# A change to a kernel

A Trainium2 kernel in Tile for eight cores. Each change is traced through the code before it is run; then its result is given, and at the end why.

## The reference

~~~python
import numpy as np
import jax
import jax.numpy as jnp
def _softmax(x, axis=-1):
    return jax.nn.softmax(x, axis=axis)
def _gelu(x):
    return jax.nn.gelu(x, approximate=True)
def _silu(x):
    return jax.nn.silu(x)
def _sigmoid(x):
    return jax.nn.sigmoid(x)
def _layernorm(x, axis=-1, eps=1e-05):
    m = jnp.mean(x, axis=axis, keepdims=True)
    v = jnp.var(x, axis=axis, keepdims=True)
    return (x - m) / jnp.sqrt(v + eps)
def _scatter_add(tgt, idx, src, axis=0):
    return tgt.at[idx].add(src)
def _segment_sum(src, seg, n):
    return jax.ops.segment_sum(src, seg, n)
kernel_name = 'mk_seq_postln_d1_jaxref_r8_eb6085'
def setup_float32(seed: int=0):
    np.random.seed(seed)
    _w = jnp.asarray
    def _L0_attn_setup():
        import jax, jax.numpy as jnp
        import numpy as np
        MAX_DIST = 8
        GUIDANCE_WEIGHT = 0.4
        EPS_MAG = 1e-06
        EPS_COS = 1e-08
        EPS_WSUM = 1e-08
        key = jax.random.key(0)
        k1, k2 = jax.random.split(key)
        embeddings = jax.random.normal(k1, (4, 256, 128), dtype=jnp.float32)
        guidance_trajectories = jax.random.normal(k2, (64, 128), dtype=jnp.float32)
        return {'embeddings': embeddings, 'guidance_trajectories': guidance_trajectories}
    _L0_attn_in = _L0_attn_setup()
    def _L0_ffn_setup():
        import jax, jax.numpy as jnp
        import numpy as np
        B, S, D, F, E = (4, 256, 128, 512, 8)
        LN_EPS = 1e-05
        key = jax.random.key(0)
        ks = jax.random.split(key, 6)
        sc = 0.02
        return {'x': jax.random.normal(ks[0], (B, S, D), dtype=jnp.float32), 'Wr': jax.random.normal(ks[1], (D, E), dtype=jnp.float32) * sc, 'br': jnp.zeros((E,), jnp.float32), 'ln_g': jnp.ones((D,), jnp.float32), 'ln_b': jnp.zeros((D,), jnp.float32), 'W1': jax.random.normal(ks[2], (E, D, F), dtype=jnp.float32) * sc, 'b1': jnp.zeros((E, F), jnp.float32), 'W2': jax.random.normal(ks[3], (E, F, D), dtype=jnp.float32) * sc, 'b2': jnp.zeros((E, D), jnp.float32)}
    _L0_ffn_in = _L0_ffn_setup()
    _d = {'L0_attn_embeddings': _L0_attn_in['embeddings'], 'L0_attn_guidance_trajectories': _L0_attn_in['guidance_trajectories'], 'L0_ffn_Wr': _L0_ffn_in['Wr'], 'L0_ffn_br': _L0_ffn_in['br'], 'L0_ffn_ln_g': _L0_ffn_in['ln_g'], 'L0_ffn_ln_b': _L0_ffn_in['ln_b'], 'L0_ffn_W1': _L0_ffn_in['W1'], 'L0_ffn_b1': _L0_ffn_in['b1'], 'L0_ffn_W2': _L0_ffn_in['W2'], 'L0_ffn_b2': _L0_ffn_in['b2']}
    _x0 = _d['L0_attn_embeddings']
    _d['L0_attn_embeddings'] = jax.random.normal(jax.random.fold_in(jax.random.key(0), 1), (16, 256, 128), dtype=_x0.dtype)
    del _x0
    return _d
def reference_float32(L0_attn_embeddings, L0_attn_guidance_trajectories, L0_ffn_Wr, L0_ffn_br, L0_ffn_ln_g, L0_ffn_ln_b, L0_ffn_W1, L0_ffn_b1, L0_ffn_W2, L0_ffn_b2):
    def _L0_attn_ref(embeddings, guidance_trajectories):
        import jax, jax.numpy as jnp
        import numpy as np
        MAX_DIST = 8
        GUIDANCE_WEIGHT = 0.4
        EPS_MAG = 1e-06
        EPS_COS = 1e-08
        EPS_WSUM = 1e-08
        B, S, D = embeddings.shape
        W = min(MAX_DIST, S - 1)
        diffs = embeddings[:, 1:, :] - embeddings[:, :-1, :]
        pos = jnp.arange(S)[:, None]
        k = jnp.arange(W)[None, :]
        idx = pos - W + k
        valid = (idx >= 0) & (pos >= 1)
        windows = diffs[:, jnp.clip(idx, 0, S - 2), :]
        w = jnp.minimum(pos, W)
        j = k - (W - w)
        lin = jnp.where(w > 1, 0.1 + 0.9 * j / jnp.maximum(w - 1, 1), 0.1)
        pos_weights = jnp.where(valid, lin, 0.0).astype(embeddings.dtype)
        mag = jnp.linalg.norm(windows, axis=-1, keepdims=True)
        is_valid_mag = mag > EPS_MAG
        normed = jnp.where(is_valid_mag, windows / jnp.where(is_valid_mag, mag, 1.0), 0.0)
        mag_weights = jnp.tanh(mag * 2.0)
        combined = pos_weights[None, :, :, None] * mag_weights
        g_norm = jnp.linalg.norm(guidance_trajectories, axis=-1)
        a_norm = jnp.linalg.norm(normed, axis=-1)
        dots = jnp.einsum('bswd,gd->bswg', normed, guidance_trajectories)
        sims = dots / (jnp.maximum(a_norm, EPS_COS)[..., None] * jnp.maximum(g_norm, EPS_COS))
        g_weights = jax.nn.softmax(sims * 2.0, axis=-1)
        influence = jnp.einsum('bswg,gd->bswd', g_weights, guidance_trajectories)
        blended = (1.0 - GUIDANCE_WEIGHT) * normed + GUIDANCE_WEIGHT * influence
        weight_sum = jnp.maximum(combined.sum(axis=2), EPS_WSUM)
        trajectories = (blended * combined).sum(axis=2) / weight_sum
        return trajectories
    def _L0_ffn_ref(x, Wr, br, ln_g, ln_b, W1, b1, W2, b2):
        import jax, jax.numpy as jnp
        import numpy as np
        B, S, D, F, E = (4, 256, 128, 512, 8)
        LN_EPS = 1e-05
        tokens_shape = x.shape[:-1]
        xt = x.reshape(-1, x.shape[-1])
        router_logits = xt @ Wr + br
        router_probs = jax.nn.softmax(router_logits, axis=-1)
        gates = jnp.max(router_probs, axis=-1, keepdims=True)
        idx = jnp.argmax(router_probs, axis=-1)
        onehot = jax.nn.one_hot(idx, E, dtype=xt.dtype)
        mu = jnp.mean(xt, axis=-1, keepdims=True)
        var = jnp.mean(jnp.square(xt - mu), axis=-1, keepdims=True)
        xn = (xt - mu) * jax.lax.rsqrt(var + LN_EPS) * ln_g + ln_b
        h = jnp.einsum('te,td,edf->tf', onehot, xn, W1) + b1[idx]
        h = jax.nn.relu(h)
        y = jnp.einsum('te,tf,efd->td', onehot, h, W2) + b2[idx]
        y = y * gates
        return y.reshape(tokens_shape + (y.shape[-1],))
    x = L0_attn_embeddings
    x = _layernorm(x + _L0_attn_ref(x, L0_attn_guidance_trajectories), axis=-1)
    x = _layernorm(x + _L0_ffn_ref(x, L0_ffn_Wr, L0_ffn_br, L0_ffn_ln_g, L0_ffn_ln_b, L0_ffn_W1, L0_ffn_b1, L0_ffn_W2, L0_ffn_b2), axis=-1)
    return x
_drawn_inputs = setup_float32
def setup_float32(seed=0):
    import zlib
    import numpy as np
    out = dict(_drawn_inputs(seed))
    spreads = {'L0_ffn_br': (0.0, 0.376),
     'L0_ffn_ln_g': (1.0, 0.6),
     'L0_ffn_ln_b': (0.0, 0.8),
     'L0_ffn_b1': (0.0, 0.8),
     'L0_ffn_b2': (0.0, 0.463)}
    factors = {'L0_ffn_Wr': 2.717, 'L0_ffn_W1': 4.831, 'L0_ffn_W2': 3.854}
    for name, (base, spread) in spreads.items():
        noise = np.random.default_rng([zlib.crc32(name.encode()), seed]).standard_normal(out[name].shape)
        drawn = base * np.exp(spread * noise) if base else spread * noise
        out[name] = jnp.asarray(drawn.astype(out[name].dtype))
    for name, factor in factors.items():
        out[name] = (out[name] * factor).astype(out[name].dtype)
    return out
def setup_inputs():
    return {k: jnp.asarray(v).astype(jnp.bfloat16) for k, v in setup_float32(0).items()}
def reference(**inputs):
    out = reference_float32(**{k: v.astype(jnp.float32) for k, v in inputs.items()})
    return jax.tree.map(lambda v: v.astype(jnp.bfloat16), out)
~~~

## The kernel

This version passes the check below.

~~~python
import numpy as np
import ml_dtypes
from concourse import mybir
import concourse.bass as bass
from concourse.libnrt import logical_to_physical_core_id, PhysicalAddress, get_dma_mask_from_physical
F32 = mybir.dt.float32
BF = mybir.dt.bfloat16
U32 = mybir.dt.uint32
ACT = mybir.ActivationFunctionType
ALU = mybir.AluOpType
AX = mybir.AxisListType
def input_shard_spec():
    ax = ("core_a", "core_b", "hbm")
    return {"L0_attn_embeddings": (ax, None, None), "L0_ffn_W1": (ax, None, None), "L0_ffn_b1": (ax, None)}
def _consts():
    bf = ml_dtypes.bfloat16
    at = np.zeros((256, 256), np.float32)
    rs = np.ones(256, np.float32)
    for s in range(1, 256):
        w = min(s, 8)
        rs[s] = 10.0 * (w - 1) if w > 1 else 10.0
        for k in range(w):
            at[s - w + k, s] = (w - 1) + 9 * k if w > 1 else 1.0
    a = at.reshape(128, 2, 128, 2).transpose(0, 1, 3, 2).reshape(128, 512).astype(bf)
    cf = (1e-8 * rs.reshape(128, 2)).astype(np.float32)
    cf = np.concatenate([cf, np.arange(128, dtype=np.float32)[:, None], np.zeros((128, 1), np.float32)], 1)
    return a, cf
ORDER = ((0, 3, 4, 5, 2, 1, 6, 7), (0, 3, 4, 1, 5, 2, 6, 7))
UNITS = (
    ((0, 0, "A"), (0, 1, "A"), (3, 0, "A"), (3, 1, "A"), (4, 0, "A"), (4, 1, "A"), (5, 0, "A"), (5, 1, "A"),
     (1, 0, "A"), (1, 1, "A"), (2, 0, "D"), (2, 1, "A"), (6, 0, "A"), (6, 1, "D"), (7, 0, "A"), (7, 1, "A")),
    ((0, 0, "E"), (3, 0, "A"), (0, 1, "E"), (3, 1, "A"), (4, 0, "A"), (4, 1, "A"), (1, 0, "D"), (1, 1, "A"),
     (5, 0, "A"), (5, 1, "D"), (2, 0, "A"), (2, 1, "D"), (6, 0, "A"), (6, 1, "A"), (7, 0, "D"), (7, 1, "A")),
)
HOW = (
    {0: "W", 3: "V", 4: "V", 5: "Q", 1: "V", 2: "Q", 6: "P", 7: "P"},
    {0: "E", 3: "V", 4: "Q", 1: "V", 5: "P", 2: "V", 6: "P", 7: "P"},
)
AHEAD = 3
def kernel(tc, ins, outs):
    nc = tc.nc
    x, g = ins["L0_attn_embeddings"], ins["L0_attn_guidance_trajectories"]
    out = outs[0]
    V, S, T, P = nc.vector, nc.scalar, nc.tensor, nc.gpsimd
    at_np, cf_np = _consts()
    at_d = nc.inline_tensor(at_np, name="at")
    cf_d = nc.inline_tensor(cf_np, name="cf")
    E = mybir.EngineType
    with (
        tc.sbuf_pool(name="k", bufs=1) as k,
        tc.sbuf_pool(name="w", bufs=2) as w,
        tc.sbuf_pool(name="hsp", bufs=6) as hsp,
        tc.sbuf_pool(name="xmp", bufs=16) as xmp,
        tc.psum_pool(name="pa", bufs=6) as pa,
        tc.psum_pool(name="py", bufs=1) as py,
    ):
        gsb = k.tile([64, 128], BF, name="gsb")
        nc.sync.dma_start(out=gsb[:], in_=g[:, :])
        xt = k.tile([128, 2, 2, 128], BF, name="xt")
        nc.sync.dma_start(out=xt[:], in_=x.rearrange("b (p j) d -> p b j d", j=2))
        warm = k.tile([128, 2], F32, name="warm")
        wr = k.tile([128, 8], BF, name="wr")
        nc.sync.dma_start(out=wr[:], in_=ins["L0_ffn_Wr"][:, :])
        lg = k.tile([128, 2], BF, name="lg")
        nc.sync.dma_start(out=lg[:, 0:1], in_=ins["L0_ffn_ln_g"].rearrange("(p o) -> p o", o=1))
        nc.sync.dma_start(out=lg[:, 1:2], in_=ins["L0_ffn_ln_b"].rearrange("(p o) -> p o", o=1))
        w1 = k.tile([128, 512], BF, name="w1")
        nc.sync.dma_start(out=w1[:], in_=ins["L0_ffn_W1"].rearrange("o d f -> d (o f)"))
        b1 = k.tile([1, 512], BF, name="b1")
        nc.sync.dma_start(out=b1[:], in_=ins["L0_ffn_b1"][:, :])
        atb = k.tile([128, 512], BF, name="atb")
        nc.sync.dma_start(out=atb[:], in_=at_d[:])
        cf = k.tile([128, 4], F32, name="cf_sb")
        nc.sync.dma_start(out=cf[:], in_=cf_d[:])
        brb = k.tile([128, 8], BF, name="brb")
        nc.sync.dma_start(out=brb[:], in_=ins["L0_ffn_br"].rearrange("(o e) -> o e", o=1).broadcast_to([128, 8]))
        b2 = k.tile([8, 128], BF, name="b2")
        nc.sync.dma_start(out=b2[:], in_=ins["L0_ffn_b2"][:, :])
        w2 = k.tile([128, 8, 4, 128], BF, name="w2")
        for q in range(2):
            nc.sync.dma_start(out=w2[:, 4 * q:4 * q + 4], in_=ins["L0_ffn_W2"][4 * q:4 * q + 4].rearrange("e (p c) d -> p e c d", c=4))
        at = atb[:].rearrange("p (a j q) -> p a j q", a=2, j=2)
        epsr, iotap = cf[:, 0:2], cf[:, 2:3]
        ones = k.tile([128, 128], BF, name="ones")
        ident_t = k.tile([128, 128], BF, name="ident")
        shift_t = k.tile([128, 128], BF, name="shift")
        nident_t = k.tile([128, 128], BF, name="nident")
        ident, shift, nident = ident_t[:], shift_t[:], nident_t[:]
        mh = k.tile([128, 8], F32, name="mh")
        xTs = k.tile([128, 2, 2, 132], BF, name="xTs")
        xn = k.tile([128, 2, 2, 128], BF, name="xn")
        every = k.tile([128, 2, 8, 256], BF, name="every")
        mine = [k.tile([128, 2, 128], BF, name=f"mine{h}") for h in range(2)]
        junk = k.tile([128, 1024], F32, name="junk")
        gss = k.tile([64, 2], F32, name="gss")
        gn = k.tile([64, 128], BF, name="gn")
        gw = k.tile([128, 2, 72], BF, name="gw")
        gT = k.tile([128, 64], BF, name="gT")
        g4 = k.tile([64, 137], BF, name="g4")
        cw = k.tile([128, 8], F32, name="cw")
        xws = k.tile([128, 2, 2, 8], F32, name="xws")
        brf = k.tile([128, 8], F32, name="brf")
        mm = k.tile([128, 128], BF, name="mm")
        lgf = k.tile([128, 2], F32, name="lgf")
        wp = k.tile([128, 8, 512], BF, name="wp")
        wmine = k.tile([128, 512], BF, name="wmine")
        nrow = k.tile([1, 128], BF, name="nrow")
        yb = [py.tile([128, 2, 128], F32, name=f"yb{h}") for h in range(2)]
        D = [dict() for _ in range(2)]
        def warmup(n, cols=128):
            wm = pa.tile([128, 512], F32, name="wm", tag="A")
            for _ in range(n):
                T.matmul(wm[:, 0:cols], lhsT=ones[:], rhs=(ones[:] if cols == 128 else atb[:, 0:cols]), start=True, stop=True, skip_group_check=True)
        def setup():
            V.memset(ones[:], 1.0)
            V.memset(warm[:], 0.0)
            S.activation(warm[:, 1:2], warm[:, 0:1], ACT.Exp)
            P.affine_select(ident, ones[:], pattern=[[-1, 128]], compare_op=ALU.is_equal, fill=0.0, base=0, channel_multiplier=1)
            P.affine_select(shift, ones[:], pattern=[[-1, 128]], compare_op=ALU.is_equal, fill=0.0, base=-1, channel_multiplier=1)
            P.memset(mh[:], -0.5)
            P.memset(every[:, 1, 1:6, :], 0.0)
            V.tensor_scalar(nident, ident, -1.0, None, ALU.mult)
            V.memset(xTs[:, :, 0, 128:132], 0.0)
            V.memset(xn[:, :, :, 0], 1.0)
            V.memset(g4[:, 128:129], 0.0)
            V.memset(nrow[:], -1.0)
        def gss_():
            V.scalar_tensor_tensor(junk[0:64, 0:128], gsb[:], 1.0, gsb[:], ALU.mult, ALU.mult, accum_out=gss[:, 0:1])
            V.tensor_scalar(gss[:, 0:1], gss[:, 0:1], 1e-16, None, ALU.max)
            P.tensor_tensor(gss[:, 1:2], gss[:, 0:1], mh[0:64, 0:1], ALU.pow)
            V.memset(every[:, 0, 1:6, :], 0.0)
            V.tensor_copy(gw[:, 0, 64:72], wr[:])
            V.tensor_scalar(gw[:, 1, 64:72], wr[:], -1.0, None, ALU.mult)
            V.tensor_scalar(g4[:, 0:128], gsb[:], 0.4, None, ALU.mult)
        def front_pe(h):
            d = D[h]
            d["pd"] = pd = pa.tile([128, 512], F32, name="pd", tag="A")
            d["dif"] = dif = pd[:, 0:256].rearrange("p (j d) -> p j d", j=2)
            T.matmul(dif, lhsT=nident, rhs=xt[:, h], start=True, stop=False, skip_group_check=True)
            for j in range(2):
                T.matmul(dif[:, j], lhsT=(shift if j else ident), rhs=xt[:, h, 1 - j, :], start=False, stop=True, skip_group_check=True)
            d["pt"] = pt = pa.tile([128, 1024], BF, name="pt", tag="A")
            for j in range(2):
                T.transpose(pt[:, 128 * j:128 * j + 128], xt[:, h, j, :], ident)
        def front_ss(h):
            d = D[h]
            dif = d["dif"]
            d["ss"] = ss = w.tile([128, 2], F32, name="ss")
            S.activation(junk[:, 256 * h:256 * h + 128], dif[:, 0], ACT.Square, accum_out=ss[:, 0:1])
            S.activation(junk[:, 256 * h + 128:256 * h + 256], dif[:, 1], ACT.Square, accum_out=ss[:, 1:2])
            V.tensor_copy(xTs[:, h, :, 0:128], d["pt"][:, 0:256].rearrange("p (j q) -> p j q", j=2))
        def front_iv(h):
            d = D[h]
            sc = w.tile([128, 2], F32, name="sc")
            V.tensor_scalar(sc[:], d["ss"][:], 1e-19, None, ALU.max)
            d["iv"] = iv = w.tile([128, 2], F32, name="iv")
            P.tensor_tensor(iv[:], sc[:], mh[:, 0:2], ALU.pow)
        def gprep_a():
            V.tensor_scalar(gn[:], gsb[:], gss[:, 1:2], 2.0, ALU.mult, ALU.mult)
            D[0]["ptg"] = ptg = pa.tile([128, 1024], BF, name="ptg", tag="A")
            T.transpose(ptg[:, 0:64], gn[:], ident[0:64, 0:64])
            T.transpose(ptg[:, 64:128], gsb[:], ident[0:64, 0:64])
        def gprep_b():
            ptg = D[0]["ptg"]
            V.tensor_copy(gw[:, 0, 0:64], ptg[:, 0:64])
            S.mul(gw[:, 1, 0:64], ptg[:, 0:64], -1.0)
            S.copy(gT[:], ptg[:, 64:128])
        def gprep3():
            D[0]["psg"] = psg = pa.tile([128, 512], F32, name="psg", tag="A")
            T.matmul(psg[0:64, 0:8], lhsT=gT[:], rhs=wr[:], start=True, stop=True, skip_group_check=True)
            T.matmul(psg[:, 16:24], lhsT=ones[:], rhs=wr[:], start=True, stop=True, skip_group_check=True)
            for b in range(2):
                for j in range(2):
                    T.matmul(psg[:, 32 + 16 * b + 8 * j:40 + 16 * b + 8 * j], lhsT=xTs[:, b, j, 0:128], rhs=wr[:], start=True, stop=True, skip_group_check=True)
        def gprep4():
            psg = D[0]["psg"]
            V.tensor_scalar(g4[:, 129:137], psg[0:64, 0:8], 0.4, None, ALU.mult)
            V.tensor_scalar(cw[:], psg[:, 16:24], -1.0, None, ALU.mult)
            V.tensor_copy(xws[:].rearrange("p b j e -> p (b j e)"), psg[:, 32:64])
        def mprep():
            V.tensor_scalar(mm[:], ident, lgf[:, 0:1], None, ALU.mult)
            V.tensor_scalar(mm[0:1, :], nrow[:], lgf[0:1, 0:1], None, ALU.mult)
            V.tensor_copy(mm[:, 0:1], lg[:, 1:2])
        def wprep_pe():
            D[0]["pw"] = pw = pa.tile([128, 512], F32, name="pw", tag="A")
            T.matmul(pw[:], lhsT=mm[:], rhs=w1[:], start=True, stop=False)
            T.matmul(pw[:], lhsT=ident[0:1, :], rhs=b1[:], start=False, stop=True)
        def wprep_evac():
            S.copy(wmine[:], D[0]["pw"][:])
        def gather():
            with tc.collective(replica_groups=[list(range(8))], shared_outs=[wp[:]], sems=1) as cc:
                (recv,) = cc.sems
                cc.remote_dma_broadcast_einops(wp[:], wmine[:], remote_sem=recv, repeat="R p f -> S p R f")
                cc.wait_inc(recv, 16, acquire=[wp[:]])
        def attn(h):
            d = D[h]
            dif, pd, ss, iv = d["dif"], d["pd"], d["ss"], d["iv"]
            dw = pd[:, 256:272].rearrange("p (j c) -> p j c", j=2)
            po = pa.tile([128, 512], F32, name="po", tag="A")
            dots = po[:, 0:128].rearrange("p (j c) -> p j c", j=2)
            for j in range(2):
                hi = xTs[:, h, 1, 0:128] if j == 0 else xTs[:, h, 0, 1:129]
                T.matmul(dots[:, j], lhsT=hi, rhs=gw[:, 0, 0:64], start=True, stop=False, skip_group_check=True)
                T.matmul(dots[:, j], lhsT=xTs[:, h, j, 0:128], rhs=gw[:, 1, 0:64], start=False, stop=True, skip_group_check=True)
            for j in range(2):
                hi = xTs[:, h, 1, 0:128] if j == 0 else xTs[:, h, 0, 1:129]
                T.matmul(dw[:, j], lhsT=hi, rhs=gw[:, 0, 64:72], start=True, stop=False, skip_group_check=True)
                T.matmul(dw[:, j], lhsT=xTs[:, h, j, 0:128], rhs=gw[:, 1, 64:72], start=False, stop=True, skip_group_check=True)
            yield
            inv = w.tile([128, 2], F32, name="inv")
            V.scalar_tensor_tensor(inv[:], ss[:], 1e-12, iv[:], ALU.is_gt, ALU.mult)
            mag = w.tile([128, 2], F32, name="mag")
            V.tensor_tensor(mag[:], ss[:], iv[:], ALU.mult)
            nm = w.tile([128, 2], F32, name="nm")
            V.tensor_reduce(nm[:], dots, AX.X, ALU.max, negate=True)
            bi = w.tile([128, 2], F32, name="bi")
            V.tensor_tensor(bi[:], nm[:], inv[:], ALU.mult)
            c = w.tile([128, 2], F32, name="c")
            S.activation(c[:], mag[:], ACT.Tanh, scale=2.0)
            ex = w.tile([128, 2, 64], F32, name="ex")
            den = w.tile([128, 2], F32, name="den")
            for j in range(2):
                S.activation(ex[:, j], dots[:, j], ACT.Exp, bias=bi[:, j:j + 1], scale=inv[:, j:j + 1], accum_out=den[:, j:j + 1])
            yield
            cs = w.tile([128, 2], F32, name="cs")
            V.scalar_tensor_tensor(cs[:], c[:], 0.6, inv[:], ALU.mult, ALU.mult)
            cn = [w.tile([128, 137], BF, name=f"cn{j}") for j in range(2)]
            V.tensor_scalar(cn[0][:, 0:128], dif[:, 0], cs[:, 0:1], None, ALU.mult)
            S.mul(cn[1][:, 0:128], dif[:, 1], cs[:, 1:2])
            for j in range(2):
                P.tensor_copy(cn[j][:, 128:129], c[:, j:j + 1])
            yield
            rd = w.tile([128, 2], F32, name="rd")
            Q = w.tile([128, 2, 64], BF, name="Q")
            for j in range(2):
                V.reciprocal(rd[:, j:j + 1], den[:, j:j + 1])
                V.tensor_scalar(Q[:, j], ex[:, j], rd[:, j:j + 1], c[:, j:j + 1], ALU.mult, ALU.mult)
            if h:
                yield
            for j in range(2):
                V.tensor_scalar(cn[j][:, 129:137], dw[:, j], cs[:, j:j + 1], None, ALU.mult)
            yield
            ws = po[:, 128:130]
            for j in range(2):
                for a in range(2):
                    T.matmul(ws[:, j:j + 1], lhsT=at[:, a, j], rhs=cn[a][:, 128:129], start=(a == 0), stop=(a == 1), skip_group_check=True)
            paq = pa.tile([128, 512], F32, name="paq", tag="A")
            for a in range(2):
                T.matmul(paq[0:64, 0:256], lhsT=Q[:, a], rhs=at[:, a].rearrange("p j q -> p (j q)"), start=(a == 0), stop=(a == 1))
            aq = w.tile([64, 2, 128], BF, name="aq")
            S.copy(aq[:], paq[0:64, 0:256].rearrange("p (j q) -> p j q", j=2))
            rw = w.tile([128, 2], F32, name="rw")
            V.tensor_tensor(rw[:], ws, epsr, ALU.max)
            V.reciprocal(rw[:], rw[:])
            if h:
                yield
            pn = pa.tile([128, 512], F32, name="pn", tag="A")
            num = pn[:, 0:274].rearrange("p (j c) -> p j c", j=2)
            first = True
            for j in range(2):
                for a in range(2):
                    T.matmul(num[:, j], lhsT=at[:, a, j], rhs=cn[a][:], start=first, stop=False, skip_group_check=True)
                    first = False
            yield
            for j in range(2):
                T.matmul(num[:, j], lhsT=aq[:, j], rhs=g4[:], start=False, stop=True, skip_group_check=True)
            yield
            z = w.tile([128, 2, 128], F32, name="z")
            zw = w.tile([128, 2, 8], F32, name="zw")
            st = w.tile([128, 2, 6], F32, name="st")
            mv = w.tile([128, 2, 2], F32, name="mv")
            for j in range(2):
                V.scalar_tensor_tensor(z[:, j], num[:, j, 0:128], rw[:, j:j + 1], xt[:, h, j, :], ALU.mult, ALU.add)
            yield
            for j in range(2):
                V.bn_stats(st[:, j], z[:, j])
            for j in range(2):
                V.bn_aggr(mv[:, j], st[:, j])
            vv = w.tile([128, 2, 2], F32, name="vv")
            V.tensor_scalar(vv[:, 0], mv[:, :, 1], 1e-5, None, ALU.add)
            V.tensor_scalar(vv[:, 1], mv[:, :, 1], 1.0 + 1e-5, 1e-10, ALU.mult, ALU.add)
            rr = w.tile([128, 2, 2], F32, name="rr")
            P.tensor_tensor(rr[:, 0], vv[:, 0], mh[:, 0:2], ALU.pow)
            P.tensor_tensor(rr[:, 1], vv[:, 1], mh[:, 0:2], ALU.pow)
            for j in range(2):
                V.scalar_tensor_tensor(zw[:, j], num[:, j, 129:137], rw[:, j:j + 1], xws[:, h, j], ALU.mult, ALU.add)
            for j in range(2):
                V.scalar_tensor_tensor(zw[:, j], cw[:], mv[:, j, 0:1], zw[:, j], ALU.mult, ALU.add)
            yield
            lo = w.tile([128, 2, 8], F32, name="lo")
            for j in range(2):
                V.scalar_tensor_tensor(lo[:, j], zw[:, j], rr[:, 0, j:j + 1], brf[:], ALU.mult, ALU.add)
            m8 = w.tile([128, 2, 8], F32, name="m8")
            x8 = w.tile([128, 2, 8], U32, name="x8")
            for j in range(2):
                V.max(m8[:, j], lo[:, j])
            nb = w.tile([128, 1], F32, name="nb")
            xi = w.tile([128, 2], BF, name="xi")
            for j in range(2):
                V.max_index(x8[:, j], m8[:, j], lo[:, j])
            V.scalar_tensor_tensor(nb[:], mv[:, 0, 0:1], -1.0, rr[:, 1, 0:1], ALU.mult, ALU.mult)
            V.tensor_copy(xi[:], x8[:, :, 0])
            S.activation(xn[:, h, 0, 1:128], z[:, 0, 1:128], ACT.Identity, scale=rr[:, 1, 0:1], bias=nb[:])
            V.tensor_scalar(xn[:, h, 1, 1:128], z[:, 1, 1:128], mv[:, 1, 0:1], rr[:, 1, 1:2], ALU.subtract, ALU.mult)
            yield
            pmi = pa.tile([128, 512], F32, name="pmi", tag="A")
            for j in range(2):
                T.matmul(pmi[:, 128 * j:128 * j + 128], lhsT=xi[:, j:j + 1].broadcast_to([128, 128]), rhs=ident, start=True, stop=True, skip_group_check=True)
            pxn = pa.tile([128, 1024], BF, name="pxn", tag="A")
            for j in range(2):
                T.transpose(pxn[:, 128 * j:128 * j + 128], xn[:, h, j], ident)
            d["mis"] = mis = w.tile([128, 256], BF, name="mis")
            S.copy(mis[:], pmi[:, 0:256])
            d["xnT"] = xnT = w.tile([128, 256], BF, name="xnT")
            d["pxn"] = pxn
            yield
            V.tensor_copy(xnT[:], pxn[:, 0:256])
            d["z"], d["mv"], d["rr"], d["lo"], d["m8"] = z, mv, rr, lo, m8
            yield
        def masks(h):
            d = D[h]
            mis, xnT = d["mis"], d["xnT"]
            d["msk"] = msk = {}
            for e in ORDER[h]:
                msk[e] = m = xmp.tile([128, 256], BF, name="m")
                how = HOW[h][e]
                if how in "VW":
                    V.scalar_tensor_tensor(m[:], mis[:], float(e), xnT[:] if how == "V" else d["pxn"][:, 0:256], ALU.is_equal, ALU.mult)
                else:
                    (P if how == "Q" else V).tensor_scalar(m[:], mis[:], float(e), None, ALU.is_equal)
                    if how != "E":
                        P.tensor_tensor(m[:], m[:], xnT[:], ALU.mult)
                yield
        def gate(h):
            d = D[h]
            lo, m8, z, mv, rr = d["lo"], d["m8"], d["z"], d["mv"], d["rr"]
            ngm = w.tile([128, 2], F32, name="ngm")
            V.tensor_scalar(ngm[:], m8[:, :, 0], -1.0, None, ALU.mult)
            el = w.tile([128, 2, 8], F32, name="el")
            gd = w.tile([128, 2], F32, name="gd")
            for j in range(2):
                S.activation(el[:, j], lo[:, j], ACT.Exp, bias=ngm[:, j:j + 1], accum_out=gd[:, j:j + 1])
            if h:
                S.activation(warm[:, 1:2], warm[:, 0:1], ACT.Sqrt)
            yield
            rg = w.tile([128, 2], F32, name="rg")
            V.tensor_tensor(rg[:], rr[:, 0], gd[:], ALU.mult)
            d["eg"] = eg = w.tile([128, 2], F32, name="eg")
            V.scalar_tensor_tensor(eg[:], gd[:], 1e-5, gd[:], ALU.mult, ALU.mult)
            d["ohT"] = ohT = w.tile([8, 256], BF, name="ohT")
            V.tensor_scalar(ohT[:], d["mis"][0:8, :], iotap[0:8], None, ALU.is_equal)
            d["x1"] = x1 = w.tile([128, 2, 128], BF, name="x1")
            for j in range(2):
                P.tensor_scalar(x1[:, j], z[:, j], mv[:, j, 0:1], rg[:, j:j + 1], ALU.subtract, ALU.mult)
            yield
        def ffn(h):
            d = D[h]
            xnT, msk = d["xnT"], d["msk"]
            y = yb[h]
            hs = {}
            def second(i):
                e, u, _ = UNITS[h][i]
                last = i == len(UNITS[h]) - 1
                for j in range(2):
                    for c2 in range(2):
                        T.matmul(y[:, j], lhsT=hs[i][:, c2, 128 * j:128 * j + 128], rhs=w2[:, e, 2 * u + c2, :], start=(i == 0 and j == 0 and c2 == 0), stop=(last and c2 == 1), skip_group_check=True)
            n = len(UNITS[h])
            def first(i):
                e, u, how = UNITS[h][i]
                m = msk[e]
                src = xnT if how == "E" else m
                hp = pa.tile([128, 2, 256], F32, name="hp", tag="A")
                for c2 in range(2):
                    T.matmul(hp[:, c2], lhsT=wp[:, e, 2 * u + c2::4], rhs=src[:], start=True, stop=True, skip_group_check=True)
                hs[i] = hsp.tile([128, 2, 256], BF, name="hs")
                if how == "E":
                    V.scalar_tensor_tensor(hs[i][:], hp[:], 0.0, m[:].rearrange("p (o t) -> p o t", o=1).broadcast_to([128, 2, 256]), ALU.max, ALU.mult)
                elif how == "D":
                    V.tensor_scalar(hs[i][:], hp[:], 0.0, None, ALU.max)
                else:
                    S.activation(hs[i][:], hp[:], ACT.Relu)
            for i in range(n):
                if i < n - 1:
                    first(i)
                if i == n - 2:
                    first(n - 1)
                if i >= AHEAD:
                    second(i - AHEAD)
                yield
            second(n - 3)
            yield
            for j in range(2):
                T.matmul(y[:, j], lhsT=d["ohT"][:, 128 * j:128 * j + 128], rhs=b2[:], start=False, stop=False, skip_group_check=True)
                T.matmul(y[:, j], lhsT=ident, rhs=d["x1"][:, j], start=False, stop=False, skip_group_check=True)
            for i in range(n - 2, n):
                second(i)
                yield
        def tail(h):
            d = D[h]
            y = yb[h]
            st2 = w.tile([128, 2, 6], F32, name="st2")
            mv2 = w.tile([128, 2, 2], F32, name="mv2")
            r3 = w.tile([128, 2], F32, name="r3")
            v3 = w.tile([128, 2], F32, name="v3")
            ym = w.tile([128, 128], F32, name="ym")
            for j in range(2):
                V.bn_stats(st2[:, j], y[:, j])
            for j in range(2):
                V.bn_aggr(mv2[:, j], st2[:, j])
            if h:
                for j in range(2):
                    S.activation(v3[:, j:j + 1], mv2[:, j, 1:2], ACT.Sqrt, bias=d["eg"][:, j:j + 1])
                V.tensor_scalar(ym[:], y[:, 1], mv2[:, 1, 0:1], None, ALU.subtract)
                V.reciprocal(r3[:], v3[:])
            else:
                V.tensor_tensor(v3[:], mv2[:, :, 1], d["eg"][:], ALU.add)
                P.tensor_tensor(r3[:], v3[:], mh[:, 0:2], ALU.pow)
                V.tensor_scalar(ym[:], y[:, 1], mv2[:, 1, 0:1], None, ALU.subtract)
            yield
            V.tensor_scalar(mine[h][:, 0], y[:, 0], mv2[:, 0, 0:1], r3[:, 0:1], ALU.subtract, ALU.mult)
            S.mul(mine[h][:, 1], ym[:], r3[:, 1:2])
            yield
        ov = out.rearrange("(r b) (p j) d -> p b r (j d)", r=8, j=2)
        def send(h):
            nc.sync.dma_start(out=ov[:, h, 0], in_=mine[h][:].rearrange("p j d -> p (j d)"))
            with tc.collective(replica_groups=[list(range(8))], shared_outs=[every[:, h, 1:]], sems=1, alternate_barrier_sems=not h) as cc:
                recv = cc.sems[0]
                for arm in tc.SwitchCoreId([mybir.EngineType.Pool], n=128):
                    lgc = arm.logical
                    r = lgc % 8
                    tgt = logical_to_physical_core_id(lgc - r, 0, trn_type="TRN2")
                    pa_ = PhysicalAddress.from_phys(tgt)
                    if r:
                        mask = get_dma_mask_from_physical(arm.pa.phys, tgt)
                        cc.remote_dma(every[:, h, r, :], mine[h][:].rearrange("p j d -> p (j d)"), remote_sem=recv, pid=pa_.pnc, routing_id=pa_.rid, dma_engine_mask=mask)
                    else:
                        cc.wait_entry_barrier(synchronizes=[every[:, h, 1:]])
                        cc.wait_inc(recv, 16 * 3 + 8 * 4, acquire=[every[:, h, 1:]])
            nc.sync.dma_start(out=ov[:, h, 1:], in_=every[:, h, 1:])
        allc = {E.PE, E.Pool, E.DVE, E.Activation}
        gens = {"a": attn(0), "b": attn(1), "f": ffn(0), "F": ffn(1), "t": tail(0), "m": masks(0), "M": masks(1), "g": gate(0), "G": gate(1)}
        def emit(seq):
            for t in seq.split():
                if t in gens:
                    next(gens[t], None)
                elif t[0] == "w":
                    warmup(int(t[1:]), 512)
                elif t[0] == "*":
                    for _ in gens[t[1]]:
                        pass
        with tc.manual_schedule(engines=allc):
            setup()
            warmup(23)
            gss_()
            front_pe(0)
            warmup(3)
            gprep_a()
            front_pe(1)
            V.tensor_copy(lgf[:], lg[:])
            front_ss(0)
            front_iv(0)
            gprep_b()
            mprep()
            front_ss(1)
            front_iv(1)
            gens["a"], gens["b"] = attn(0), attn(1)
            emit("a b")
            gprep3()
            wprep_pe()
            emit("a a")
            wprep_evac()
            emit("a")
            gprep4()
            emit("a b")
            P.tensor_copy(brf[:], brb[:])
            P.memset(every[:, :, 6:, :], 0.0)
            gather()
            emit("a b a w9 a a b a m b a m b f f b b m m m f b f b f f f m m m g f f g b f f f b b f M M f M f M F f M F f f M F f M F t F G F F M F G t")
            send(0)
            emit("F F *F")
            for _ in tail(1):
                pass
            send(1)
~~~

## The check

Each version is built for the chip and then run in the instruction-level simulator with its race detector on. The run must end, and the outputs must be finite and agree with the reference within bounds. A version can fail by a data race, a semaphore race, a deadlock, NaN or inf, wrong values, a read of memory that it has not written, or a refusal by the build. The simulator fills memory that was never written with NaN and refuses most reads of bytes that still belong to an earlier tile. Tile gives a tile its slot at its first write; tiles of one tag take their slots in the order in which the code first writes them, while other ready work may be reordered; a deadlock over slots is found when the kernel is built.

## Change 1, to the kernel above

~~~diff
--- before.py
+++ after.py
@@ -74,8 +74,8 @@
         nc.sync.dma_start(out=cf[:], in_=cf_d[:])
         brb = k.tile([128, 8], BF, name="brb")
         nc.sync.dma_start(out=brb[:], in_=ins["L0_ffn_br"].rearrange("(o e) -> o e", o=1).broadcast_to([128, 8]))
-        b2 = k.tile([8, 128], BF, name="b2")
-        nc.sync.dma_start(out=b2[:], in_=ins["L0_ffn_b2"][:, :])
+        b2 = k.tile([128, 128], BF, name="b2")
+        nc.sync.dma_start(out=b2[0:8, :], in_=ins["L0_ffn_b2"][:, :])
         w2 = k.tile([128, 8, 4, 128], BF, name="w2")
         for q in range(2):
             nc.sync.dma_start(out=w2[:, 4 * q:4 * q + 4], in_=ins["L0_ffn_W2"][4 * q:4 * q + 4].rearrange("e (p c) d -> p e c d", c=4))
@@ -124,6 +124,7 @@
             V.memset(xn[:, :, :, 0], 1.0)
             V.memset(g4[:, 128:129], 0.0)
             V.memset(nrow[:], -1.0)
+            V.memset(b2[:], 0.0)
         def gss_():
             V.scalar_tensor_tensor(junk[0:64, 0:128], gsb[:], 1.0, gsb[:], ALU.mult, ALU.mult, accum_out=gss[:, 0:1])
             V.tensor_scalar(gss[:, 0:1], gss[:, 0:1], 1e-16, None, ALU.max)
@@ -347,8 +348,8 @@
             V.tensor_tensor(rg[:], rr[:, 0], gd[:], ALU.mult)
             d["eg"] = eg = w.tile([128, 2], F32, name="eg")
             V.scalar_tensor_tensor(eg[:], gd[:], 1e-5, gd[:], ALU.mult, ALU.mult)
-            d["ohT"] = ohT = w.tile([8, 256], BF, name="ohT")
-            V.tensor_scalar(ohT[:], d["mis"][0:8, :], iotap[0:8], None, ALU.is_equal)
+            d["ohT"] = ohT = w.tile([128, 256], BF, name="ohT")
+            V.tensor_scalar(ohT[:], d["mis"][:], iotap, None, ALU.is_equal)
             d["x1"] = x1 = w.tile([128, 2, 128], BF, name="x1")
             for j in range(2):
                 P.tensor_scalar(x1[:, j], z[:, j], mv[:, j, 0:1], rg[:, j:j + 1], ALU.subtract, ALU.mult)
@@ -475,7 +476,7 @@
             P.tensor_copy(brf[:], brb[:])
             P.memset(every[:, :, 6:, :], 0.0)
             gather()
-            emit("a b a w9 a a b a m b a m b f f b b m m m f b f b f f f m m m g f f g b f f f b b f M M f M f M F f M F f f M F f M F t F G F F M F G t")
+            emit("a b a w9 a a b a m b a m b f f b b m m m f b f b f f f m m m g f f g b f f f b b f M M f M f M F f M F G f f M F f M F t F F F M F G t")
             send(0)
             emit("F F *F")
             for _ in tail(1):
~~~

### Trace

1. The hunks in order.
 - `b2` grows from `[8, 128]` to `[128, 128]` BF in pool `k`, and its load now writes `b2[0:8, :]`.
 - `V.memset(b2[:], 0.0)` is added as the last line of `setup()`.
 - `ohT` grows to `[128, 256]` in pool `w` (bufs=2). It is now computed from all of `d["mis"]` against the whole of `iotap`.
 - The first `G` in the long emit string moves from after `t F` to after `f M F`. The second `G` stays before the final `t`.

2. Size of `b2` and `ohT`. Per partition `b2` takes 256 bytes and `ohT` 512 bytes, before and after. The Trainium skill says a tile with fewer partitions still costs its free-dimension bytes, since one offset serves all lanes, so there is no growth.

3. Operands of the new `ohT`. `mis` is a `[128, 256]` tile, wholly written by `S.copy(mis[:], pmi[:, 0:256])`. `iotap` is `cf[:, 2:3]`, which is `np.arange(128)` in fp32. Can rows 8 to 127 become nonzero? Expert indices are 0 to 7, so row 8 compares against 8.0 and row 127 against 127.0, and both give 0. Rows 0 to 7 are as before. All operands start at partition 0 in SBUF, so the quadrant question does not arise.

4. The matmul `lhsT=d["ohT"][:, 128 * j:128 * j + 128], rhs=b2[:]` now contracts over K=128 instead of 8. Output `y[:, j]` is still 128 by 128 in the same bank, with `start=False`. Rows 8 to 127 of `ohT` are zero, and rows 8 to 127 of `b2` must be finite. The memset covers them, so there is no NaN from unwritten SBUF.

5. Moved `G`: are its inputs set? `gate(1)` reads `d["lo"]`, `d["m8"]`, `d["z"]`, `d["mv"]` and `d["rr"]` on its first trip, all set before the 13th yield of `attn(1)`. Counting `b` tokens: one in the first emit, one in `a b`, then in the long string 3; 4, 5, 6; 7, 8; 9, 10; 11; 12, 13, all before the first `M M`. The moved `G` comes later, so every key exists.

6. Moved `G`: slots and tables. Tags `ngm`, `el` and `gd` have two slots each, and `gate(0)` and `gate(1)` are the only users, so no slot is reused. The step ends with `ACT.Sqrt` on `warm`. Does an Exp follow it and need another table? Both `g` steps precede it and no later trip uses Exp. Later ACT work is Relu, multiply by a scalar and Sqrt. The skill says a load is placed before any activation needing one. The move changes timing only.

7. Second `G` trip: it writes `eg`, `ohT` and `x1` before the last `t`, and `ffn(1)` reads `ohT` and `x1` only after `second(n - 3)`, which falls in `F F *F` after `send(0)`. Writers precede readers here.

8. Who writes `b2` rows 0 to 7 last? The load `nc.sync.dma_start(out=b2[0:8, :], in_=ins["L0_ffn_b2"][:, :])` stands in the body at tile creation. `setup()` is called much later, inside `tc.manual_schedule`. So the program order is DMA into rows 0:8, then memset of rows 0:127. The two overlap in rows 0:8.

9. Is the overlap a race, or ordered? Tile tracks write-after-write and adds the waits, so VectorE waits for the full DMA completion and then zeroes everything. Can that wait cycle? The input loads on the sync queue depend on no VectorE work, so it clears. The pair is ordered, in the harmful direction.

10. The consequence: `b2` is all zero for every reader, and no later line reloads it. Both `ffn(0)` and `ffn(1)` add `ohT.T @ 0`. The reference adds `b2[idx]` with spread 0.463.

11. Is the loss small enough to hide? The kernel normalises FFN plus `x1`, where `x1` is the normalised row times `gd` (1/gate). Router logits spread near 0.7 over 8 experts, so the gate is roughly 0.3 and `x1` about 3. With an FFN part near 1.5 to 2 the row spread is near 4. Dropping 0.46 leaves about a tenth of the output's spread as error on every token, far above bf16 rounding.

12. Ranking: the zeroed bias is certain on every schedule and finite. The wider `ohT` and the moved `G` close. The forecast is wrong values.

Verdict before the run: it gives wrong values (chance of passing: 4 in 100).

### Result

The version gave wrong values.

~~~text
AssertionError: relative error 1.102616e-01 > 2e-2
assert 0.11026160918191698 < 0.02
~~~

## Trying a fix

Steps 8 to 10 found it: the zeroed `b2` bias explains the relative error 1.102616e-01 against 2e-2, near step 11's estimate. A repair must zero `b2` before its load. Moving the load behind `V.memset(b2[:], 0.0)` keeps the wide matmul and all VectorE work in `setup()`.

~~~diff
--- before.py
+++ after.py
@@ -76,5 +76,4 @@
         nc.sync.dma_start(out=brb[:], in_=ins["L0_ffn_br"].rearrange("(o e) -> o e", o=1).broadcast_to([128, 8]))
         b2 = k.tile([128, 128], BF, name="b2")
-        nc.sync.dma_start(out=b2[0:8, :], in_=ins["L0_ffn_b2"][:, :])
         w2 = k.tile([128, 8, 4, 128], BF, name="w2")
         for q in range(2):
@@ -126,4 +125,5 @@
             V.memset(nrow[:], -1.0)
             V.memset(b2[:], 0.0)
+            nc.sync.dma_start(out=b2[0:8, :], in_=ins["L0_ffn_b2"][:, :])
         def gss_():
             V.scalar_tensor_tensor(junk[0:64, 0:128], gsb[:], 1.0, gsb[:], ALU.mult, ALU.mult, accum_out=gss[:, 0:1])
~~~

The load now follows the memset in program order, so rows 0 to 7 end with the bias and rows 8 to 127 stay zero. The new wait runs from the sync queue to VectorE; no work before the memset needs `b2` or a load queued behind it. `send` already issues sync DMAs inside `manual_schedule`, so the placement should build. Sizes are unchanged. A fault hidden by the first, in the wide `ohT` or the moved `G`, remains a small risk. Chance of passing: 93 in 100.

The patched version passed the check.

The pass confirms that the bias survives once its load follows the memset, and that the wide `ohT` and the moved `G` hold; the patched version was not run on a chip. The patch cures the fault and gives up the load's early place, now behind the `w2` loads. Zeroing `b2` beside its creation, ahead of the load, should also serve by the same rule. "A repair must zero `b2` before its load" is too strict: a zero fill that writes only rows 8 to 127 would leave the bias in either order.

## Why change 1 failed

The rule that decides it is that Tile keeps overlapping writes in code order, so the last one written wins. Before the change `b2` had eight rows and the load was its only writer, so nothing could erase the bias.

A chip would also give wrong values, since the program itself erases the bias; not run there.

The trace in hindsight. The outcome and its cause were both reached. Step 8 decided it by placing the DMA before the memset in program order; steps 9 and 10 closed it with the ordering and the missing reload. Step 8 is false in "memset of rows 0:127": `b2[:]` on 128 rows is slice 0:128. Step 11's estimate of the error holds, but its FFN part "near 1.5 to 2" is low: the scales in `setup_float32` for W1, W2, `ln_g`, `ln_b` and b1 put it near 2.4, which still leaves the row spread near 4. The pass of the patched version, which keeps the `ohT` widening and the earlier `G`, bears out the conclusions of steps 3 to 7 for the simulator only.

To carry over. When a tile is widened and padded with a full memset, check whether the memset is issued before or after the load of its live rows; ordered writes still leave whichever comes last.
